# A change to a kernel

A Trainium2 kernel in Tile. Each change is traced through the code before it is run; then its result is given, and at the end why.

## The inputs

From the reference program:

~~~python
kernel_name = 'mk_adaln_ffn_d2_seqx_r4_bd91c2'
~~~

The reference program's inputs, by name, type and shape:

~~~text
x: float32 [128, 64, 1024]
cond_128: float32 [128, 128]
fside_S_0: float32 [64]
L0_cond_W0: float32 [128, 128]
L0_cond_b0: float32 [128]
L0_cond_W1: float32 [128, 128]
L0_cond_b1: float32 [128]
L0_cond_W2: float32 [128, 8]
L0_cond_b2: float32 [8]
L0_cond_weight: float32 [8, 64, 64, 1]
L0_cond_bias_k: float32 [8, 64]
L0_ffn_W_base: float32 [1024, 1024]
L0_ffn_b_base: float32 [1024]
L0_ffn_W_gate: float32 [8, 1024]
L0_ffn_W_thr: float32 [1, 1024]
L0_ffn_b_thr: float32 [1]
L0_ffn_A: float32 [8, 16, 1024]
L0_ffn_B: float32 [8, 1024, 16]
L1_cond_weight: float32 [64, 16, 9]
L1_cond_c_weight: float32 [64, 128]
L1_ffn_gate_w: float32 [8, 1024]
L1_ffn_base_w: float32 [1024, 1024]
L1_ffn_base_b: float32 [1024]
L1_ffn_lora_A: float32 [8, 16, 1024]
L1_ffn_lora_B: float32 [8, 1024, 16]
~~~

## The kernel

This version passes the check below. Parts that the changes do not touch are left out, as marked.

~~~python
# ... lines 1 to 3 stand in the diff
from concourse import mybir
from concourse.masks import make_identity
# ... lines 6 to 11 stand in the diff
AX = mybir.AxisListType
PSUM = bass.MemoryType.PSUM
DRAM = bass.MemoryType.DRAM
P = 128
H = 1024
KC = H // P
KH = KC // 2
NBLK = 64
NSUP = NBLK // 2
E = 8
ER = 128
NG = ER + 10
CUT = {
# ... lines 25 to 27 left out
NR = 292
NCOL = 2 * 290 + 2 * 292
PIECE = 73
@with_exitstack
def two_layers(
    ctx: ExitStack,
    tc: tile.TileContext,
# ... lines 35 to 41 stand in the diff
    lb0: bass.AP,
    toep: bass.AP,
    w1a: bass.AP,
    w1b: bass.AP,
    bias1: bass.AP,
    lb1: bass.AP,
    out: bass.AP,
):
    nc = tc.nc
# ... lines 51 to 56 stand in the diff
    res = ctx.enter_context(tc.tile_pool(name="res", bufs=2))
    ps_m = ctx.enter_context(tc.tile_pool(name="ps_m", bufs=2, space=PSUM))
    ps_c = ctx.enter_context(tc.tile_pool(name="ps_c", bufs=6, space=PSUM))
    def psm(name):
# ... lines 61 to 85 stand in the diff
            (0, P), (P, 2 * P), (2 * P, 3 * P), (3 * P, 3 * P + E), (3 * P + E, 3 * P + E + 64),
            (3 * P + E + 64, 3 * P + E + 65), (3 * P + E + 65, 3 * P + E + 66),
# ... lines 88 to 94 stand in the diff
    nc.gpsimd.iota(iota, pattern=[[1, E]], base=0, channel_multiplier=0, allow_small_or_imprecise_dtypes=True)
    diag = const.tile([P, 8, P], F32, name="diag", tag="toep")
    nc.gpsimd.memset(diag[:, 0:4], 0.0)
    nbthr = const.tile([P, 1], F32, name="nbthr")
    nc.vector.tensor_scalar_mul(nbthr, bthr_sb, -1.0)
    def xtile(name, slot):
        return xin.tile([P, 8 * (P + 1)], F32, name=name, tag=f"x{slot}")
    def load_x(i):
        t = xtile(f"x_{i}", i // 2 % 2)
        nc.sync.dma_start(out=t[:, 0:H], in_=x[i])
        return t[:, 0:H]
    def split(t, raw, c):
        nc.scalar.copy(t[:, 0, c], raw)
        nc.vector.tensor_sub(t[:, 1, c], raw, t[:, 0, c].bitcast(F32))
    class Weights:
        SUMS = {5: (0, 1), 6: (3, 5), 7: (3, 0), 4: (2, 6)}
# ... lines 111 to 157 stand in the diff
    class Ahead:
        def __init__(self):
            self.room = diag[:, 4:8].rearrange("p k c -> p (k c)")
            self.w = {
                (g, p): dram.tile([P, 2, KH * CUT[g][0]], F32, name=f"wd{g}{p}") for g in "ab" for p in (4, 5, 6, 7)
            }
            self.queue = []
            self.pair = 3
            self.steps = self.all()
        def slot(self, i, k=1):
            v = self.room[:, i * PIECE : (i + k) * PIECE]
            return v if k == 1 else v.rearrange("p (k c) -> p k c", k=k)
        def later(self, out, in_):
            self.queue.append((out, in_))
        def split(self, s, dst, c0, m):
            i = self.pair
            self.pair = 8 - i
            hi, lo = self.slot(i)[:, 0:m], self.slot(i + 1)[:, 0:m]
            nc.vector.tensor_copy(hi.bitcast(FR), s)
            nc.vector.tensor_sub(lo.bitcast(FR), s, hi)
            self.later(dst[:, :, c0 : c0 + m], self.slot(i, 2)[:, :, 0:m])
        def all(self):
            units = [(W, c) for W in (W1a, W1b) for c in range(0, KH * W.n, PIECE)]
            def load(i, u, q):
                if u < len(units):
                    W, c = units[u]
                    m = min(PIECE, KH * W.n - c)
                    self.later(self.slot(i)[:, 0:m], W.src[:, q, c : c + m])
            for i in range(3):
                load(i, 0, i)
            yield
            yield
            for u, (W, c) in enumerate(units):
                m = min(PIECE, KH * W.n - c)
                s0, s1, s2 = (self.slot(i)[:, 0:m] for i in range(3))
                nc.gpsimd.tensor_sub(s0, s1, s0)
                yield
                self.split(s0, self.w[W.g, 5], c, m)
                nc.gpsimd.tensor_sub(s1, s2, s1)
                nc.gpsimd.tensor_sub(s0, s2, s0)
                load(2, u, 3)
                yield
                self.split(s1, self.w[W.g, 7], c, m)
                load(1, u + 1, 1)
                yield
                self.split(s0, self.w[W.g, 6], c, m)
                nc.gpsimd.tensor_sub(s2, s2, s0)
                load(0, u + 1, 0)
                yield
                self.split(s2, self.w[W.g, 4], c, m)
                load(2, u + 1, 2)
                yield
        def step(self):
            for out_, in_ in self.queue:
# ... lines 212 to 219 stand in the diff
        nc.scalar.dma_start(out=t, in_=src.partition_broadcast(P))
        return t
    order = tc.manual_schedule()
    order.__enter__()
    def spin(name, n):
        t = psc(name)
        for _ in range(n):
            nc.tensor.matmul(t, lhsT=warm[:, 0:P], rhs=warm, start=True, stop=True)
    W0a = Weights(w0a, 0, "a")
# ... lines 229 to 312 stand in the diff
        def __init__(self, name):
            self.name = name
            self.op = {}
# ... lines 316 to 324 stand in the diff
            nc.scalar.copy(h, self.t[p])
            l = half.tile([P, KH, P], FR, name=f"l{p}_{self.name}", tag="l" + p)
            nc.vector.tensor_sub(l, self.t[p], h.bitcast(F32))
            self.op[p] = (h, l)
        def s1(self, eng=nc.gpsimd):
            self.new("S1")
            eng.tensor_add(self.t["S1"], self.t["A21"], self.t["A22"])
        def s2(self):
            self.t["S2"] = t = self.t["A11"]
            nc.vector.tensor_sub(t, self.t["S1"], t)
        def s3(self):
            self.t["S3"] = t = self.t["A21"]
            nc.vector.tensor_sub(t, self.t["A11"], t)
# ... lines 338 to 366 stand in the diff
        wt = w[p]
        for k in range(KH):
            for m, (lhs, rhs) in enumerate(((h, 0), (h, 1), (l, 0))):
                nc.tensor.matmul(
                    ps[:, 0:n], lhsT=lhs[:, k], rhs=wt[:, rhs, k],
                    start=first and k == 0 and m == 0, stop=k == KH - 1 and m == 2,
                    skip_group_check=not first,
                )
    class Nothing:
        def __getattr__(self, name):
            return lambda *_: None
    class Pair:
        def __init__(self, src, layer, Wa, Wb, B, gating):
            self.name = src.name
            self.src = src
            self.W, self.B = {"a": Wa, "b": Wb}, B
            self.gating = gating
            self.bank = {}
            self.r = {}
            self.hw = {}
# ... lines 387 to 392 left out
        def rtile(self, g, what, bufs=1):
# ... lines 394 to 398 left out
        def part(self, g, what):
            n = CUT[g][0]
            nc.vector.tensor_add(self.rtile(g, what), self.bank[g + "Y"][:, 0:n], self.r[g + "p1"][:, 0:n])
# ... lines 402 to 433 left out
        def moe(self, g, b):
            t, d = {"X": (0, 0), "Z": (0, 1), "V": (1, 0), "Y": (1, 1)}[b]
            n, _, off = CUT[g]
# ... lines 437 to 444 left out
        def add_resid(self, eng, dst, g, t, d, other=None):
# ... lines 446 to 453 left out
        def done(self, g, b):
# ... lines 455 to 457 left out
            if b == "X":
                self.rtile(g, "c11", 2)
                dst = self.r[g + "c11"]
                self.add_resid(nc.vector, dst, g, 0, 0, self.bank[g + "X"])
            else:
                dst = src = self.r[g + {"Z": "r1", "V": "r2", "Y": "p1"}[b]]
                if g + b == "bZ":
                    self.rtile(g, "c11", 2)
                    dst = self.r[g + "c11"]
                nc.vector.tensor_add(dst[:, o:m], self.bank[g + b][:, o:m], src[:, o:m])
            self.src.store(t, c0, c1, dst[:, o:m])
    def pieces(v, row, c0, c1):
        _, nrow, width = v.shape
# ... lines 471 to 485 left out
    def gate0(nm, g):
# ... lines 487 to 497 left out
        ad = small.tile([P, E], F32, name=f"ad_{nm}", tag="ad")
        nc.vector.tensor_scalar(ad, ex, er, th, ALU.mult, ALU.subtract)
        nc.vector.tensor_scalar_max(ad, ad, 0.0)
        ws = small.tile([P, 1], F32, name=f"ws_{nm}", tag="ws")
        nc.vector.tensor_reduce(ws, ad, AX.X, ALU.add)
        wz = small.tile([P, 1], F32, name=f"wz_{nm}", tag="wz")
        nc.vector.scalar_tensor_tensor(wz, ws, 0.0, ws, ALU.is_equal, ALU.add)
        nc.vector.reciprocal(wz, wz)
        w = small.tile([P, E], F32, name=f"w_{nm}", tag="wt")
        nc.vector.tensor_scalar(w, ad, wz, 2.0, ALU.mult, ALU.mult)
        return w
    class Source0(Tokens):
        def __init__(self, j):
            super().__init__(f"a{j}")
            self.rows = aggb
            self.j = j
            self.x = {}
            self.ab = {}
        def loads(self, after=None):
            for t in (1, 0):
                i = 2 * self.j + t
                self.x[t] = load_x(i)
            self.mixing()
# ... lines 521 to 529 stand in the diff
        def block(self, t, n):
            p = (("A11", "A12"), ("A21", "A22"))[t][n]
            self.new(p)
            m = psm(f"mx_{self.name}_{t}_{n}")
            xt = self.x[t]
            dg = diag[:, 2 * (self.j % 2) + t, :]
            for q in range(KH):
                k = KH * n + q
                nc.tensor.matmul(
                    m[:, q * P : (q + 1) * P], lhsT=xt[:, k * P : (k + 1) * P], rhs=dg, start=True, stop=True
                )
            nc.vector.tensor_add(
                self.t[p],
                m.rearrange("p (k c) -> p k c", k=KH),
                self.ab[t].unsqueeze(1).to_broadcast([P, KH, P]),
            )
        def plus(self, t):
            nc.gpsimd.tensor_add(self.x[t], self.x[t], bias0_sb)
# ... lines 548 to 556 left out
    def gate1(nm, g):
# ... lines 558 to 574 left out
        nc.vector.scalar_tensor_tensor(
            o2, iota, ix[:, 1:2], w2.to_broadcast([P, E]), ALU.is_equal, ALU.mult
        )
        w = small.tile([P, E], F32, name=f"w_{nm}", tag="wt")
        nc.vector.tensor_add(w, o1, o2)
        return w
    class Source1(Tokens):
        def __init__(self, j):
            super().__init__(f"b{j}")
            self.rows = ctxb
            self.j = j
            self.x = {}
            self.ab = {}
            self.r = {}
        def loads(self):
            for t in (1, 0):
                i = 2 * self.j + t
                xf = xtile(f"xc_{i}", 0)
                xc = xf.rearrange("p (s t) -> p s t", s=8)
                nc.gpsimd.memset(xc[0:64, :, 0:1], 0.0)
                nc.gpsimd.memset(xc[64:128, :, P : P + 1], 0.0)
                v = x1[i].rearrange("(g c) s t -> s c g t", c=16)
                for s in range(8):
# ... lines 598 to 603 stand in the diff
            for t in (0, 1):
                i = 2 * self.j + t
                r = xtile(f"xr_{i}", 1)
                rv = r[:, 0:H].rearrange("p (s t) -> p s t", s=8)
                nc.sync.dma_start(out=rv[:, 4:8], in_=x1[i][:, 0:4])
                nc.sync.dma_start(out=rv[:, 0:4], in_=x1[i][:, 4:8])
                self.r[t] = r[:, 0:H]
        def residual_plus(self):
            for t in (0, 1):
                nc.gpsimd.tensor_add(self.r[t], self.r[t], bias1_sb)
        def block(self, t, n):
            lo_, hi_ = (("A11", "A12"), ("A21", "A22"))[t]
            if n == 0:
                self.new(lo_)
                self.new(hi_)
            m = psm(f"cv_{self.name}_{t}_{n}")
            xc = self.x[t]
            for g in range(4):
                for j in range(2):
                    nc.tensor.matmul(
                        m[:, g * P : (g + 1) * P],
                        lhsT=xc[:, 4 * n + g, j : j + P],
                        rhs=toep_sb[:, g, j, :],
                        start=j == 0,
                        stop=j == 1,
                    )
            mv = m.rearrange("p (g q o) -> p g q o", g=4, q=8)
            bv = self.ab[t][:, 64 * n : 64 * n + 64].rearrange("p (g o) -> p g o", g=4).unsqueeze(2)
            for q0, p in ((0, lo_), (KH, hi_)):
                nc.vector.tensor_add(
                    self.t[p][:, :, 64 * n : 64 * n + 64].rearrange("p q (g o) -> p g q o", g=4),
                    mv[:, :, q0 : q0 + KH],
                    bv.to_broadcast([P, 4, KH, 16]),
                )
        def resid(self, t, c0, c1):
# ... lines 639 to 656 stand in the diff
        pr.prod("a", 6)
        pr.part("a", "r1")
        at("a6")
        pr.prod("a", 2)
        pr.gate(0)
        pr.src.residual_plus()
        at("a2")
        pr.prod("a", 7)
        pr.part("a", "r2")
        pr.rest("a")
        at("a7")
        pr.prod("a", 5)
        pr.both("a")
        at("a5")
        pr.prod("a", 4)
        pr.turn(0)
        pr.gate(1)
# ... lines 674 to 681 stand in the diff
        pr.prod("b", 4)
        nxt.block(1, 0)
        nxt.block(1, 1)
        nxt.load_ab(0)
        pr.turn(1)
        at("b4")
        pr.prod("b", 1)
        pr.keep("b")
        nxt.s1()
        nxt.parts("A22")
        for b in "VY":
            pr.moe("a", b)
            pr.done("a", b)
        at("b1")
        pr.prod("b", 6)
        pr.part("b", "r1")
        pr.rest("b")
        nxt.block(0, 0)
        nxt.block(0, 1)
        nxt.plus(1)
        at("b6")
        pr.prod("b", 2)
        nxt.parts("A11")
        nxt.s3()
        nxt.s2()
        at("b2")
        pr.prod("b", 7)
        pr.part("b", "r2")
        nxt.parts("S2")
        at("b7")
        pr.prod("b", 5)
        pr.both("b")
        nxt.plus(0)
        nxt.parts("A12")
        for b in "XV":
            pr.moe("b", b)
            pr.done("b", b)
        nxt.s4()
        at("b5")
        pr.prod("b", 3)
        nxt.parts("S3")
        for b in "YZ":
            pr.moe("b", b)
            pr.done("b", b)
        nxt.parts("S1")
        nxt.parts("S4")
# ... lines 728 to 872 stand in the diff
        src = nxt
    order.__exit__(None, None, None)
def _layout(a):
    import numpy as np
    f = {k: np.asarray(v) for k, v in a.items()}
    perm = np.arange(H).reshape(P, 8)[:, [4, 5, 6, 7, 0, 1, 2, 3]].T.reshape(-1)
    major = np.arange(H).reshape(P, 8).T.reshape(-1)
    def weights(base, low, gates, order, rows):
        bt = base.T[:, order]
        head = np.zeros((H, NG), np.float32)
        head[:, 0:ER] = low.reshape(ER, H).T
        n = ER
        for g in gates:
            head[:, n : n + g.shape[0]] = g.T
            n += g.shape[0]
        res = []
        for g in "ab":
            n, halves, _ = CUT[g]
            q = np.zeros((2, 2, P, KH, n), np.float32)
            for d, (o, c0, c1) in enumerate(halves):
                w = np.zeros((H, n), np.float32)
                if o:
# ... lines 895 to 904 stand in the diff
        for n, halves, off in CUT.values():
            for d, (o, c0, c1) in enumerate(halves):
                res[:, off + d * n + o : off + d * n + o + c1 - c0] = bt[:, c0:c1]
        return res
    w0 = weights(
        f["L0_ffn_W_base"], f["L0_ffn_A"], [f["L0_ffn_W_gate"], f["L0_ffn_W_thr"]], perm,
        lambda w: w.reshape(2, KH, P, -1).transpose(0, 2, 1, 3),
    )
    ident = np.arange(H)
    w1 = weights(
        f["L1_ffn_base_w"], f["L1_ffn_lora_A"], [f["L1_ffn_gate_w"]], ident,
        lambda w: w.reshape(P, 2, KH, -1).transpose(1, 0, 2, 3),
    )
    mw = f["L0_cond_weight"][..., 0]
    cw = f["L1_cond_weight"].reshape(4, 16, 16, 9)
    toep = np.zeros((8, 16, 4, 2, 8, 16), np.float32)
    for s in range(8):
        for j in range(2):
            for p in range(8):
                k = 8 * j + s - p
                if 0 <= k <= 8:
                    toep[s, :, :, j, p, :] = cw[:, :, :, k].transpose(2, 0, 1)
    d = {
        "x": f["x"].reshape(NBLK, P, H),
        "chain": np.concatenate(
            [
                f["cond_128"].T, f["L0_cond_W0"], f["L0_cond_W1"], f["L0_cond_W2"], f["L1_cond_c_weight"].T,
                f["L0_cond_b0"].reshape(P, 1), f["L0_cond_b1"].reshape(P, 1),
            ],
# ... lines 934 to 947 stand in the diff
    return {k: np.ascontiguousarray(v) for k, v in d.items()}
def kernel(**inputs):
    import concourse.bacc as bacc
    from concourse.bass_utils import run_bass_kernel_spmd as run
    nc = bacc.Bacc("TRN2", target_bir_lowering=False, num_devices=1)
    arrays, args = {}, []
    for name, a in _layout(inputs).items():
        arrays[f"in_{name}"] = a
        args.append(nc.dram_tensor(f"in_{name}", a.shape, mybir.dt.from_np(a.dtype), kind="ExternalInput").ap())
    args.append(nc.dram_tensor("out_0", (NBLK, P, H), F32, kind="ExternalOutput").ap())
    with tile.TileContext(nc) as tc:
        two_layers(tc, *args)
    r = run(nc, [arrays], core_ids=[0])
    return r.results[0]["out_0"].reshape(P, 64, H)
~~~

## The check

Each version is built for the chip and then run in the instruction-level simulator with its race detector on. The run must end, and the outputs must be finite and agree with the reference within bounds. A version can fail by a data race, a semaphore race, a deadlock, NaN or inf, wrong values, a read of memory that it has not written, or a refusal by the build. The simulator fills memory that was never written with NaN and refuses most reads of bytes that still belong to an earlier tile. Tile gives a tile its slot at its first write; tiles of one tag take their slots in the order in which the code first writes them, while other ready work may be reordered; a deadlock over slots is found when the kernel is built.

## Change 1, to the kernel above

~~~diff
--- before.py
+++ after.py
@@ -1,3 +1,4 @@
+import itertools
 from contextlib import ExitStack
 import concourse.bass as bass
 import concourse.tile as tile
@@ -6,6 +7,7 @@
 from concourse._compat import with_exitstack
 F32 = mybir.dt.float32
 FR = mybir.dt.float32r
+BF = mybir.dt.bfloat16
 U32 = mybir.dt.uint32
 AF = mybir.ActivationFunctionType
 ALU = mybir.AluOpType
@@ -35,7 +37,9 @@
     x: bass.AP,
     chain: bass.AP,
     rows: bass.AP,
-    mixwb: bass.AP,
+    mixi: bass.AP,
+    mixw: bass.AP,
+    mixb: bass.AP,
     w0a: bass.AP,
     w0b: bass.AP,
     bias0: bass.AP,
@@ -51,6 +55,7 @@
     const = ctx.enter_context(tc.tile_pool(name="const", bufs=1))
     dram = ctx.enter_context(tc.tile_pool(name="dram", bufs=1, space=DRAM))
     wa_pool = ctx.enter_context(tc.tile_pool(name="wa", bufs=1))
+    wb_pool = ctx.enter_context(tc.tile_pool(name="wb", bufs=1))
     xin = ctx.enter_context(tc.tile_pool(name="xin", bufs=2))
     half = ctx.enter_context(tc.tile_pool(name="half", bufs=1))
     small = ctx.enter_context(tc.tile_pool(name="small", bufs=2))
@@ -61,25 +66,34 @@
         return ps_m.tile([P, 512], F32, name=name, tag="m")
     def psc(name):
         return ps_c.tile([P, 512], F32, name=name, tag="c")
-    start = tc.tile_pool(name="start", bufs=1)
-    startup = start.__enter__()
-    warm = startup.tile([P, 512], mybir.dt.bfloat16, name="warm")
+    def room(pool, tag):
+        return pool.tile([P, 2, KH * CUT[tag[1]][0]], F32, name=f"room_{tag}_{next(serial)}", tag=tag)
+    serial = itertools.count()
+    warm = res.tile([P, 512], BF, name="warm", tag="c11", bufs=2)
     nc.vector.memset(warm, 0.0)
-    hot = startup.tile([P, 1], F32, name="hot")
+    scratch = const.tile([P, 2 * NCOL], F32, name="scratch", tag="lora")
+    taken = 0
+    def take(n):
+        nonlocal taken
+        taken += n
+        return scratch[:, taken - n : taken]
+    hot = take(1)
     nc.scalar.activation(hot, warm[:, 0:1], AF.Gelu)
-    chain_sb = startup.tile([P, 3 * P + E + 64 + 2], F32, name="chain_sb")
+    chain_sb = take(3 * P + E + 64 + 2)
     nc.sync.dma_start(out=chain_sb, in_=chain)
-    mixwb_sb = startup.tile([P, 64 * 65], F32, name="mixwb_sb")
-    nc.gpsimd.memset(mixwb_sb[:, 0 : 32 * 65], 0.0)
-    nc.vector.memset(mixwb_sb[:, 32 * 65 :], 0.0)
-    for q in range(4):
-        nc.sync.dma_start(out=mixwb_sb[0:E, q * 1040 : (q + 1) * 1040], in_=mixwb[:, q * 1040 : (q + 1) * 1040])
-    attT = startup.tile([P, P], F32, name="attT")
-    nc.vector.memset(attT, 0.0)
-    rows_sb = startup.tile([P, E + 64], F32, name="rows_sb")
+    rows_sb = take(E + 64)
     nc.scalar.dma_start(out=rows_sb, in_=rows[0 : E + 64].partition_broadcast(P))
     bthr_sb = const.tile([P, 1], F32, name="bthr_sb")
     nc.scalar.dma_start(out=bthr_sb, in_=rows[E + 64 :].partition_broadcast(P))
+    mixi_sb = take(E * 64)
+    nc.sync.dma_start(out=mixi_sb, in_=mixi)
+    mixw_sb = room(wb_pool, "wb2").rearrange("p a c -> p (a c)")[:, 0:2048].rearrange("p (a c) -> p a c", a=2)
+    nc.gpsimd.memset(mixw_sb, 0.0)
+    mixb_sb = take(64)
+    nc.vector.memset(mixb_sb, 0.0)
+    nc.sync.dma_start(out=mixb_sb[0:E], in_=mixb)
+    attT = take(P)
+    nc.vector.memset(attT, 0.0)
     cond_sb, cW0_sb, cW1_sb, cW2_sb, cwT_sb, cb0_sb, cb1_sb = (
         chain_sb[:, c0:c1]
         for c0, c1 in (
@@ -88,7 +102,6 @@
         )
     )
     cb2_sb, fs_sb = rows_sb[:, 0:E], rows_sb[:, E : E + 64]
-    mixw_sb, mixb_sb = mixwb_sb[:, 0 : 64 * 64], mixwb_sb[:, 64 * 64 :]
     ident = const.tile([P, P], F32, name="ident")
     make_identity(nc, ident)
     iota = const.tile([P, E], F32, name="iota")
@@ -111,47 +124,35 @@
         def __init__(self, src, layer, g):
             self.src, self.layer, self.g = src, layer, g
             self.n = CUT[g][0]
+            self.pool = wa_pool if g == "a" else wb_pool
             self.w = {}
             self.raw = {}
         def __getitem__(self, p):
             return self.w[p]
-        def alloc(self, pool, ps=range(1, 8)):
-            for p in ps:
-                self.w[p] = pool.tile(
-                    [P, 2, KH, self.n], FR, name=f"w{self.layer}{self.g}{p}", tag=f"w{self.g}{p}"
-                )
-        def load(self, ks, room, q0=0):
-            nq = room.shape[2]
-            for i, k in enumerate(ks):
-                nc.sync.dma_start(out=room[:, i], in_=self.src[k][:, q0 : q0 + nq])
-            for q in range(nq):
-                self.raw[(1, 0, 3, 2)[q0 + q], ks] = room[:, :, q]
-        def sum(self, p, ks, room=None, eng=nc.gpsimd):
+        def alloc(self, p):
+            self.w[p] = self.pool.tile(
+                [P, 2, KH, self.n], FR, name=f"w{self.layer}{self.g}{p}", tag=f"w{self.g}{p}"
+            )
+        def view(self, r):
+            return r[:, 0 : KH * self.n].rearrange("p (k c) -> p k c", k=KH)
+        def load(self, p, r, eng=nc.sync):
+            eng.dma_start(out=r[:, 0 : KH * self.n], in_=self.src[:, (1, 0, 3, 2).index(p)])
+            self.raw[p] = self.view(r)
+        def sum(self, p, r=None):
             a, b = self.SUMS[p]
-            if room is None:
-                room = self.raw[a if p == 4 else b, ks]
-            eng.tensor_sub(room, self.raw[a, ks], self.raw[b, ks])
-            self.raw[p, ks] = room
-        def move(self, p, ks, room):
-            nc.scalar.copy(room, self.raw[p, ks])
-            self.raw[p, ks] = room
-        def split(self, p, ks):
-            split(self.w[p], self.raw[p, ks], slice(ks[0], ks[-1] + 1))
+            r = self.raw[a if p in (4, 6) else b] if r is None else self.view(r)
+            nc.gpsimd.tensor_sub(r, self.raw[a], self.raw[b])
+            self.raw[p] = r
+        def split(self, p):
+            self.alloc(p)
+            for k in range(0, KH, 2):
+                split(self.w[p], self.raw[p][:, k : k + 2], slice(k, k + 2))
     class Lora:
         def __init__(self, src, name):
             self.src, self.name = src, name
-        def load(self):
-            self.t = const.tile([P, 2, NCOL], FR, name=self.name, tag="lora")
-            for g in "ab":
-                n, _, off = CUT[g]
-                for d in range(2):
-                    c = slice(off + d * n, off + d * n + n)
-                    r = res.tile([P, NR], F32, name=f"{self.name}{off}_{d}", tag="c11", bufs=2)
-                    nc.sync.dma_start(out=r[:, 0:n], in_=self.src[:, c])
-                    split(self.t, r[:, 0:n], c)
-        def load_at(self, room):
-            self.raw = room
-            nc.sync.dma_start(out=room, in_=self.src)
+        def load(self, r, eng=nc.sync):
+            self.raw = r[:, 0:NCOL]
+            eng.dma_start(out=self.raw, in_=self.src)
         def split(self):
             self.t = const.tile([P, 2, NCOL], FR, name=self.name, tag="lora")
             split(self.t, self.raw, slice(0, NCOL))
@@ -212,8 +213,8 @@
                 nc.scalar.dma_start(out=out_, in_=in_)
             self.queue = []
             next(self.steps, None)
-        def fetch(self, W, pool, p):
-            W.alloc(pool, (p,))
+        def fetch(self, W, p):
+            W.alloc(p)
             nc.gpsimd.dma_start(out=W[p], in_=self.w[W.g, p].rearrange("p h (k c) -> p h k c", k=KH))
     def bias_row(src, name):
         t = const.tile([P, H], F32, name=name, tag="bias")
@@ -229,84 +230,113 @@
     W0b = Weights(w0b, 0, "b")
     W1a = Weights(w1a, 1, "a")
     W1b = Weights(w1b, 1, "b")
-    W0a.alloc(wa_pool)
-    K01, K23 = (0, 1), (2, 3)
-    for ks in (K01, K23):
-        W0a.load(ks, startup.tile([P, 2, 4, W0a.n], F32, name=f"st0a{ks[0]}"))
-    xs = {t: load_x(t) for t in (1, 0)}
-    queue = [(p, ks) for p in (1, 2, 3, 6, 7, 5, 4) for ks in (K01, K23)]
-    def fill(n):
-        for _ in range(min(n, len(queue))):
-            W0a.split(*queue.pop(0))
+    B0 = Lora(lb0, "lora0")
+    B1 = Lora(lb1, "lora1")
+    r4, r1, r6, r5, r7 = (room(wb_pool, f"wb{p}") for p in (4, 1, 6, 5, 7))
+    xs = {}
+    W0a.load(1, r4[:, 0])
+    xs[1] = load_x(1)
+    W0a.load(0, r4[:, 1])
+    W0a.load(3, r1[:, 0])
+    xs[0] = load_x(0)
+    W0a.load(2, r1[:, 1])
+    for q in range(2):
+        nc.sync.dma_start(out=mixw_sb[0:E, q], in_=mixw[:, q * 1024 : (q + 1) * 1024])
+    W0b.load(1, r5[:, 0])
+    W0b.load(0, r5[:, 1])
+    W0b.load(3, r7[:, 0])
+    W0b.load(2, r7[:, 1])
+    B0.load(r6[:, 1])
+    bias0_sb = bias_row(bias0, "bias0_sb")
     spin("spin0", 8)
     hid = psm("hid0")
     nc.tensor.matmul(hid[:, 0:P], lhsT=cW0_sb, rhs=cond_sb, start=True, stop=True)
-    h1 = startup.tile([P, P], F32, name="h1")
+    h1 = take(P)
     nc.scalar.activation(h1, hid[:, 0:P], AF.Gelu, bias=cb0_sb)
     spin("spin1", 1)
     hid = psm("hid1")
     nc.tensor.matmul(hid[:, 0:P], lhsT=cW1_sb, rhs=h1, start=True, stop=True)
-    h2 = startup.tile([P, P], F32, name="h2")
+    h2 = take(P)
     nc.scalar.activation(h2, hid[:, 0:P], AF.Gelu, bias=cb1_sb)
     nc.scalar.activation(hot, h2[:, 0:1], AF.Exp)
     spin("spin2", 1)
     lg_ps = psm("lg_ps")
     nc.tensor.matmul(lg_ps[:, 0:E], lhsT=h2, rhs=cW2_sb, start=True, stop=True)
     spin("spin3", 6)
-    lg = startup.tile([P, E], F32, name="lg")
+    sel = take(2 * P).rearrange("p (t b c) -> p t b c", t=2, b=2)
+    nc.vector.tensor_copy(
+        sel, ident[:, 0:4].rearrange("p (t b) -> p t b", t=2).unsqueeze(3).to_broadcast([P, 2, 2, 64])
+    )
+    lg = take(E)
     nc.vector.tensor_add(lg, lg_ps[:, 0:E], cb2_sb)
-    nmx = startup.tile([P, 1], F32, name="nmx0")
+    nmx = take(1)
     nc.vector.tensor_reduce(nmx, lg, AX.X, ALU.max, negate=True)
-    fill(1)
-    att = startup.tile([P, E], F32, name="att")
-    asum = startup.tile([P, 1], F32, name="asum")
+    att, asum = take(E), take(1)
     nc.scalar.activation(att, lg, AF.Exp, bias=nmx, accum_out=asum)
-    arec = startup.tile([P, 1], F32, name="arec")
+    arec = take(1)
     nc.vector.reciprocal(arec, asum)
     nc.vector.tensor_scalar_mul(att, att, arec)
-    fill(1)
+    bc_ps = psm("bc_ps")
+    for t in range(2):
+        nc.tensor.matmul(
+            bc_ps[:, t * E : (t + 1) * E], lhsT=sel[:, t].rearrange("p b c -> p (b c)"), rhs=att,
+            start=True, stop=True,
+        )
     at_ps = psm("at_ps")
     nc.tensor.transpose(at_ps[0:E, 0:P], att, ident)
+    bc = take(2 * E)
+    nc.vector.tensor_copy(bc, bc_ps[:, 0 : 2 * E])
     nc.vector.tensor_copy(attT[0:E], at_ps[0:E, 0:P])
-    spin("spin4", 2)
+    W0a.split(1)
+    def first_mix(t):
+        acc = take(64)
+        m = mixi_sb.rearrange("p (e o) -> p e o", e=E)
+        for e in range(E):
+            s = bc[:, t * E + e : t * E + e + 1]
+            if e == 0:
+                nc.vector.tensor_scalar_mul(acc, m[:, e], s)
+                continue
+            for r0, r1_, dst in (
+                ((0, P, acc),)
+                if e < E - 1
+                else ((0, 64, diag[0:64, t, 0:64]), (64, P, diag[64:P, t, 64:P]))
+            ):
+                nc.vector.scalar_tensor_tensor(
+                    dst, m[r0:r1_, e], s[r0:r1_], acc[r0:r1_], ALU.mult, ALU.add
+                )
+    ab0 = take(2 * P)
     ab_ps = psm("ab_ps")
-    nc.tensor.matmul(ab_ps[:, 0:64], lhsT=attT, rhs=mixb_sb, start=True, stop=True)
-    ab = startup.tile([P, 64], F32, name="ab")
-    nc.vector.tensor_copy(ab, ab_ps[:, 0:64])
+    for b in range(4):
+        nc.tensor.matmul(
+            ab_ps[:, b * 64 : b * 64 + 64], lhsT=attT[:, b : b + 1].to_broadcast([P, P]), rhs=mixb_sb,
+            start=True, stop=True,
+        )
+    nc.tensor.matmul(ab_ps[:, 256:320], lhsT=attT, rhs=mixb_sb, start=True, stop=True)
+    nc.tensor.matmul(ab_ps[:, 320:384], lhsT=cond_sb, rhs=cwT_sb, start=True, stop=True)
+    first_mix(1)
+    nc.vector.tensor_copy(ab0, ab_ps[:, 0:256])
+    first_mix(0)
+    ab, cx = take(64), take(64)
+    nc.vector.tensor_copy(ab, ab_ps[:, 256:320])
+    nc.vector.tensor_add(cx, ab_ps[:, 320:384], fs_sb)
     aggb = dram.tile([NBLK, P], F32, name="aggb")
     nc.scalar.dma_start(out=aggb.rearrange("n (b o) -> (n b) o", b=2), in_=ab)
-    for ks in (K01, K23):
-        W0a.sum(5, ks)
-        W0a.sum(6, ks, startup.tile([P, 2, W0a.n], F32, name=f"ts0a{ks[0]}"))
-    agg = startup.tile([P, 64, 64], F32, name="agg")
-    av = agg.rearrange("b i o -> b (i o)")
-    for q in range(8):
-        mp = psc(f"mp_{q}")
-        nc.tensor.matmul(mp, lhsT=attT, rhs=mixw_sb[:, q * 512 : (q + 1) * 512], start=True, stop=True)
-        if q % 2:
-            nc.vector.tensor_copy(av[:, q * 512 : (q + 1) * 512], mp)
-        else:
-            nc.scalar.copy(av[:, q * 512 : (q + 1) * 512], mp)
-        if q % 2:
-            fill(1)
-    cx_ps = psm("cx_ps")
-    nc.tensor.matmul(cx_ps[:, 0:64], lhsT=cond_sb, rhs=cwT_sb, start=True, stop=True)
-    spin("spin5", 8)
-    cx = startup.tile([P, 64], F32, name="cx")
-    nc.vector.tensor_add(cx, cx_ps[:, 0:64], fs_sb)
     ctxb = dram.tile([NBLK, P], F32, name="ctxb")
-    for t in (1, 0):
-        for b in range(2):
-            nc.sync.dma_start(
-                out=diag[64 * b : 64 * b + 64, t, 64 * b : 64 * b + 64], in_=agg[2 * t + b : 2 * t + b + 1]
-            )
+    nc.scalar.dma_start(out=ctxb.rearrange("n (b o) -> (n b) o", b=2), in_=cx)
+    for p in (5, 6, 7):
+        W0a.sum(p, r6[:, 0] if p == 6 else None)
     aggd = dram.tile([P, 64, 64], F32, name="aggd")
-    nc.sync.dma_start(out=aggd, in_=agg)
-    nc.scalar.dma_start(out=ctxb.rearrange("n (b o) -> (n b) o", b=2), in_=cx)
-    for p in (7, 4):
-        for ks in (K01, K23):
-            W0a.sum(p, ks)
-    fill(4)
+    agg = room(wb_pool, "wb3").rearrange("p a c -> p (a c)")[:, 0:2048].rearrange("p (a c) -> p a c", a=2)
+    def mixing(q):
+        for h in range(2):
+            mp = psm(f"mp_{q}_{h}")
+            nc.tensor.matmul(mp, lhsT=attT, rhs=mixw_sb[:, q % 2, h * 512 : h * 512 + 512], start=True, stop=True)
+            nc.scalar.copy(agg[:, q % 2, h * 512 : h * 512 + 512], mp)
+        nc.sync.dma_start(
+            out=aggd.rearrange("b i o -> b (i o)")[:, q * 1024 : (q + 1) * 1024], in_=agg[:, q % 2]
+        )
+        if q < 2:
+            nc.sync.dma_start(out=mixw_sb[0:E, q], in_=mixw[:, (q + 2) * 1024 : (q + 3) * 1024])
     x1 = [dram.tile([P, KC, P], F32, name=f"x1_{i}", tag=f"x1_{i}") for i in range(NBLK)]
     SLOT = {"A21": "ta", "A22": "tb", "A12": "tb", "S1": "tc", "A11": "td"}
     class Tokens:
@@ -316,9 +346,9 @@
             self.t = {}
         def new(self, p):
             self.t[p] = half.tile([P, KH, P], F32, name=f"{p}_{self.name}", tag=SLOT[p])
-        def load_ab(self, t, pool=None):
+        def load_ab(self, t):
             i = 2 * self.j + t
-            self.ab[t] = (pool or res).tile([P, P], F32, name=f"ab{t}_{self.name}", tag=f"ab{t if pool else 0}", bufs=1)
+            self.ab[t] = res.tile([P, P], F32, name=f"ab{t}_{self.name}", tag="ab", bufs=1)
             nc.sync.dma_start(out=self.ab[t], in_=self.rows[i].partition_broadcast(P))
         def parts(self, p):
             h = half.tile([P, KH, P], FR, name=f"h{p}_{self.name}", tag="h" + p)
@@ -338,29 +368,6 @@
         def s4(self):
             self.t["S4"] = t = self.t["A12"]
             nc.vector.tensor_sub(t, t, self.t["S2"])
-        def all(self, fill):
-            self.block(0, 0)
-            self.parts("A11")
-            self.block(1, 0)
-            self.block(1, 1)
-            self.s1(nc.vector)
-            self.parts("A22")
-            self.s3()
-            self.s2()
-            self.parts("S2")
-            self.block(0, 1)
-            fill(1)
-            self.parts("A12")
-            fill(1)
-            self.s4()
-            self.parts("S3")
-            fill(1)
-            self.parts("S1")
-            fill(1)
-            self.parts("S4")
-            fill(10)
-            self.plus(1)
-            self.plus(0)
     LEFT = {1: "A11", 2: "A12", 3: "S4", 4: "A22", 5: "S1", 6: "S2", 7: "S3"}
     def prod(p, ps, tok, w, n, first):
         h, l = tok.op[LEFT[p]]
@@ -521,9 +528,6 @@
         def mixing(self):
             for t in (1, 0):
                 i = 2 * self.j + t
-                if self.j == 0:
-                    self.load_ab(t, startup)
-                    continue
                 dg = diag[:, 2 * (self.j % 2) + t, :]
                 for b in range(2):
                     nc.sync.dma_start(out=dg[64 * b : 64 * b + 64, 64 * b : 64 * b + 64], in_=aggd[2 * i + b])
@@ -598,6 +602,8 @@
                     o = 1 if s < 4 else 0
                     nc.sync.dma_start(out=xc[16 * s : 16 * s + 16, :, o : o + P], in_=v[s])
                 self.x[t] = xc
+                if t and not self.j:
+                    nc.sync.dma_start(out=toep_sb, in_=toep)
         def plus(self, t):
             pass
         def residual(self):
@@ -639,18 +645,17 @@
             return pieces(self.r[t].rearrange("p (s t) -> p t s", s=8), lambda u: u, c0, c1)
         def store(self, t, c0, c1, src):
             nc.sync.dma_start(out=out[2 * self.j + t][:, c0:c1], in_=src)
-    def run_pair(pr, nxt, steps=None, late=False):
+    def run_pair(pr, nxt, steps=None):
         steps = steps or {}
         def at(place):
             for f in steps.get(place, ()):
                 f()
         def loads():
+            nxt.load_ab(1)
             nxt.loads()
-            nxt.load_ab(1)
         pr.src.residual()
         at("a0")
-        if not late:
-            loads()
+        loads()
         pr.prod("a", 1)
         pr.keep("a")
         at("a1")
@@ -674,8 +679,6 @@
         at("a4")
         pr.prod("a", 3)
         at("a3")
-        if late:
-            loads()
         for b in "XZ":
             pr.moe("a", b)
             pr.done("a", b)
@@ -728,145 +731,97 @@
         at("b3")
     src = Source0(0)
     src.x = xs
-    src.mixing()
-    bias0_sb = bias_row(bias0, "bias0_sb")
-    src.all(fill)
-    B0 = Lora(lb0, "lora0")
-    B0.load()
-    start.__exit__(None, None, None)
-    wb_pool = ctx.enter_context(tc.tile_pool(name="wb", bufs=1))
-    K0, K1, K2, K3 = ((k,) for k in range(KH))
-    class Second:
-        def __init__(self, W, slot):
-            self.W, self.slot = W, slot
-        def spare(self, t):
-            r = half.tile([P, KH * P], F32, name=f"st{self.W.layer}{t}{len(self.W.raw)}", tag=t)
-            return r[:, 0 : self.W.n].unsqueeze(1)
-        def load0(self):
-            W = self.W
-            for ks in (K0, K1):
-                t = xtile(f"st{W.layer}{ks[0]}", self.slot)
-                W.load(ks, t[:, 0 : 3 * W.n].rearrange("p (k q c) -> p k q c", k=1, q=3))
-        def load1(self):
-            W = self.W
-            self.own = wb_pool.tile([P, 2, 4, W.n], F32, name=f"st{W.layer}w", tag="wb5")
-            W.load(K23, self.own[:, :, 0:2])
-            W.load(K23, self.own[:, :, 2:3], 3)
-            for ks, t, q in ((K0, "tc", 3), (K1, "td", 3), (K2, "ta", 2), (K3, "tb", 2)):
-                W.load(ks, self.spare(t).unsqueeze(1), q)
-        def sums0(self):
-            W = self.W
-            for i, ks in enumerate((K0, K1)):
-                W.sum(5, ks, self.own[:, i, 3:4])
-                t = res.tile([P, NR], F32, name=f"ws{W.layer}{i}", tag="c11", bufs=2)
-                W.sum(6, ks, t[:, 0 : W.n].unsqueeze(1))
-                W.sum(7, ks)
-        def raws0(self):
-            W = self.W
-            for p in (2, 1, 3):
-                for ks in (K0, K1):
-                    W.split(p, ks)
-            for ks in (K0, K1):
-                W.sum(4, ks, eng=nc.vector)
-        def rest0(self):
-            W = self.W
-            for p in (6, 7, 4):
-                for ks in (K0, K1):
-                    W.split(p, ks)
-            for ks, t in ((K0, "tc"), (K1, "td")):
-                W.move(5, ks, self.spare(t))
-        def raws1(self):
-            W = self.W
-            W.split(1, K23)
-            W.sum(5, K23)
-            W.split(2, K23)
-            for i, ks in enumerate((K2, K3)):
-                W.split(3, ks)
-                for p in (0, 1, 2, 5):
-                    W.raw[p, ks] = W.raw[p, K23][:, i : i + 1]
-                t = res.tile([P, NR], F32, name=f"ws{W.layer}{i + 2}", tag="c11", bufs=2)
-                W.sum(6, ks, t[:, 0 : W.n].unsqueeze(1))
-                W.sum(4, ks)
-                W.sum(7, ks)
-        def rest1(self):
-            W = self.W
-            for ks, t in ((K2, "ta"), (K3, "tb")):
-                W.move(5, ks, self.spare(t))
-            for p in (6, 4, 7):
-                for ks in (K2, K3):
-                    W.split(p, ks)
-            W.alloc(wb_pool, (5,))
-            for ks in (K0, K1, K2, K3):
-                W.split(5, ks)
-    two0 = Second(W0b, 1)
-    two0.load0()
+    src.ab = {t: ab0[:, t * P : (t + 1) * P] for t in range(2)}
+    src.block(1, 0)
+    src.block(1, 1)
+    src.s1(nc.vector)
+    src.block(0, 0)
+    src.parts("A11")
+    mixing(0)
+    src.s3()
+    src.s2()
+    src.parts("S2")
+    W0a.split(6)
+    src.block(0, 1)
+    src.parts("A12")
+    W0a.split(2)
+    W0a.sum(4)
+    def step(*fs):
+        return [lambda: [f() for f in fs]]
+    def spare():
+        W = W0b
+        rooms = [half.tile([P, KH * P], F32, name=f"room_{t}", tag=t) for t in ("ta", "tb", "tc", "td")]
+        for k, r in enumerate(rooms):
+            nc.scalar.copy(r[:, 0 : W.n], W.raw[5][:, k])
+        W.raw[5] = rooms
+    def split5():
+        W = W0b
+        W.alloc(5)
+        for k in range(KH):
+            split(W[5], W.raw[5][k][:, 0 : W.n], k)
+    def part(W, p):
+        return lambda: W.split(p)
+    def total(W, p):
+        return lambda: W.sum(p)
+    def left(p):
+        return lambda: src0.parts(p)
+    src0 = src
     steps0 = {
-        "a0": [lambda: W0b.alloc(wb_pool, (1, 2, 3, 4, 6, 7)), two0.load1, two0.sums0],
-        "a1": [two0.raws0],
-        "a6": [two0.rest0],
-        "a2": [two0.raws1],
-        "a7": [two0.rest1],
+        "a1": step(lambda: mixing(1), left("S3"), part(W0a, 7), part(W0b, 1), total(W0b, 5)),
+        "a6": step(lambda: mixing(2), left("S1"), part(W0a, 5), part(W0b, 3), total(W0b, 7), total(W0b, 6)),
+        "a2": step(
+            lambda: mixing(3), left("A22"), part(W0a, 4), part(W0b, 2), total(W0b, 4),
+            lambda: src0.plus(1), lambda: src0.plus(0),
+        ),
+        "a7": step(src0.s4, left("S4"), part(W0a, 3), B0.split),
+        "a4": step(part(W0b, 4)),
+        "a3": step(spare, part(W0b, 6), part(W0b, 7), split5),
     }
-    B1 = Lora(lb1, "lora1")
     ahead = Ahead()
-    class Change:
-        def __init__(self):
-            self.raw = {}
-        def load(self, pool, tag, *ws):
-            room = pool.tile([P, 2, KH * CUT[tag[1]][0]], F32, name=f"st_{tag}", tag=tag)
-            for i, (W, p) in enumerate(ws):
-                r = room[:, i, 0 : KH * W.n].rearrange("p (k c) -> p k c", k=KH)
-                nc.sync.dma_start(
-                    out=r, in_=W.src[:, {1: 0, 3: 2, 2: 3}[p]].rearrange("p (k c) -> p k c", k=KH)
-                )
-                self.raw[W.g, p] = r
-        def split(self, W, p):
-            W.alloc(wa_pool if W is W1a else wb_pool, (p,))
-            for k in (0, 2):
-                nc.scalar.copy(W[p][:, 0, k : k + 2], self.raw[W.g, p][:, k : k + 2])
-                nc.vector.tensor_sub(
-                    W[p][:, 1, k : k + 2], self.raw[W.g, p][:, k : k + 2], W[p][:, 0, k : k + 2].bitcast(F32)
-                )
-        def fetch(self, W, p):
-            ahead.fetch(W, wa_pool if W is W1a else wb_pool, p)
-    change = Change()
-    def do(name, *args):
-        return lambda: getattr(change, name)(*args)
-    def load_lora():
-        room = wb_pool.tile([P, 2, KH * NR], F32, name="st_lora1", tag="wb7")
-        B1.load_at(room[:, 0, 0:NCOL])
-    steps_mid = {k: [ahead.step] for k in ("a6", "a2", "a5", "b1", "b6", "b7")}
+    rooms = {}
+    def load(W, p, tag, i=0):
+        def go():
+            if i == 0:
+                rooms[tag] = room(W0a.pool if tag[1] == "a" else W0b.pool, tag)
+            r = rooms[tag][:, i]
+            (B1.load(r, nc.scalar) if W is B1 else W.load(p, r, nc.scalar))
+        return go
+    def fetch(W, p):
+        return lambda: ahead.fetch(W, p)
+    def load_bias():
+        nonlocal bias1_sb
+        bias1_sb = bias_row(bias1, "bias1_sb")
+    bias1_sb = None
+    steps_mid = {k: [ahead.step] for k in ('a6', 'a2', 'a5', 'b4', 'b1', 'b6')}
     steps_last = {
-        "a1": [do("load", wa_pool, "wa1", (W1a, 2), (W1a, 3))],
-        "a2": [do("fetch", W1a, 6)],
-        "a7": [do("split", W1a, 2)],
-        "a5": [do("fetch", W1a, 7)],
-        "a3": [do("fetch", W1a, 5), do("split", W1a, 3)],
-        "b4": [do("load", wb_pool, "wb4", (W1a, 1), (W1b, 1)), do("fetch", W1a, 4)],
-        "b1": [do("split", W1a, 1)],
-        "b6": [do("load", wb_pool, "wb6", (W1b, 2), (W1b, 3))],
-        "b2": [do("split", W1b, 1)],
-        "b7": [do("fetch", W1b, 4)],
-        "b5": [load_lora],
-        "b3": [do("split", W1b, 2)],
+        "a1": step(load(W1a, 2, "wa1")),
+        "a6": step(load(W1a, 3, "wa1", 1)),
+        "a5": step(part(W1a, 2)),
+        "a4": step(fetch(W1a, 6)),
+        "a3": step(fetch(W1a, 7), part(W1a, 3), load_bias),
+        "b4": step(load(W1a, 1, "wb4")),
+        "b6": step(load(W1b, 1, "wb4", 1), part(W1a, 1), fetch(W1a, 5)),
+        "b2": step(fetch(W1a, 4), load(W1b, 2, "wb6")),
+        "b7": step(part(W1b, 1), load(W1b, 3, "wb6", 1)),
+        "b5": step(load(B1, 0, "wb7")),
+        "b3": step(part(W1b, 2)),
     }
     steps1 = {
-        "a1": [do("split", W1b, 3)],
-        "a6": [B1.split, do("fetch", W1b, 6)],
-        "a2": [do("fetch", W1b, 5)],
-        "a5": [do("fetch", W1b, 7)],
+        "a1": step(fetch(W1b, 4), part(W1b, 3)),
+        "a6": step(B1.split),
+        "a7": step(fetch(W1b, 6)),
+        "a4": step(fetch(W1b, 5)),
+        "a3": step(fetch(W1b, 7)),
     }
     for j in range(NSUP):
         last_ = j == NSUP - 1
         if last_:
             toep_sb = const.tile([P, 4, 2, P], F32, name="toep_sb", tag="toep")
-            nc.sync.dma_start(out=toep_sb, in_=toep)
         nxt = Source1(0) if last_ else Source0(j + 1)
         run_pair(
-            Pair(src, 0, W0a, W0b, B0, gate0), nxt, steps_last if last_ else steps_mid if j else steps0, j == 0
+            Pair(src, 0, W0a, W0b, B0, gate0), nxt, steps_last if last_ else steps_mid if j else steps0
         )
         src = nxt
-    bias1_sb = bias_row(bias1, "bias1_sb")
     for j in range(NSUP):
         nxt = Source1(j + 1) if j + 1 < NSUP else Nothing()
         run_pair(Pair(src, 1, W1a, W1b, B1, gate1), nxt, None if j else steps1)
@@ -895,10 +850,8 @@
                     w[:, 0:o] = head
                 w[:, o : o + c1 - c0] = bt[:, c0:c1]
                 q[:, d] = rows(w)
-            res.append(q.reshape(4, P, KH, n)[[0, 1, 3, 2]].transpose(2, 1, 0, 3))
+            res.append(q.reshape(4, P, KH * n)[[0, 1, 3, 2]].transpose(1, 0, 2))
         return res
-    def wide(q):
-        return q.transpose(1, 2, 0, 3).reshape(P, 4, -1)
     def lora(b, order):
         bt = b.transpose(0, 2, 1).reshape(ER, H)[:, order]
         res = np.zeros((ER, NCOL), np.float32)
@@ -934,14 +887,16 @@
             axis=1,
         ),
         "rows": np.concatenate([f["L0_cond_b2"], f["fside_S_0"], f["L0_ffn_b_thr"]]),
-        "mixwb": np.concatenate([mw.transpose(0, 2, 1).reshape(E, 64 * 64), f["L0_cond_bias_k"]], axis=1),
+        "mixi": np.concatenate([mw.transpose(2, 0, 1).reshape(64, E * 64)] * 2),
+        "mixw": mw.transpose(0, 2, 1).reshape(E, 64 * 64),
+        "mixb": f["L0_cond_bias_k"],
         "w0a": w0[0],
         "w0b": w0[1],
         "bias0": f["L0_ffn_b_base"],
         "lb0": lora(f["L0_ffn_B"], perm),
         "toep": toep.reshape(P, 4, 2, P),
-        "w1a": wide(w1[0]),
-        "w1b": wide(w1[1]),
+        "w1a": w1[0],
+        "w1b": w1[1],
         "bias1": f["L1_ffn_base_b"][major],
         "lb1": lora(f["L1_ffn_lora_B"], ident),
     }
~~~

### Trace

1. The diff in order.
- Imports gain `itertools` and BF. Arguments `mixi`, `mixw`, `mixb` replace `mixwb`. `wb_pool` opens at the start.
- The `start` pool goes. `room()` hands out raw tiles under weight tags; `scratch` (tag "lora") is carved by `take`; `warm` takes tag "c11".
- `Weights` loads whole products into rooms. `split` now calls `alloc` itself. `Lora.load` takes a room.
- The startup sequence is rewritten: `sel`/`bc`, `first_mix`, `ab0`, and `mixing(q)` in four quarters through `mixw_sb` (wb2) and `agg` (wb3).
- `load_ab` uses one tag "ab". `Tokens.all` is removed. `Source0.mixing` loses its j==0 branch. `toep` is loaded inside `Source1.loads`.
- `run_pair` loses `late`. `steps0`, `steps_mid`, `steps_last` and `steps1` are rewritten. The host layouts change to match.

2. Does `scratch` hold every `take`? It has 2*NCOL = 2*1164 = 2328 columns. The sum is 1+458+72+512+64+128 = 1235, then h1 and h2 to 1491, sel 256 to 1747, lg, nmx, att, asum, arec to 1766, bc to 1782, ab0 to 2038, two acc to 2166, ab and cx to 2294. It fits.

3. Are `first_mix` and its operands right? `sel[p,t,b,c] = ident[p,2t+b]`, so the matmul gives `bc` partition 64b+c the value att[2t+b, e]. `mixi` is mw.transpose(2,0,1), rows i and columns (e,o), stacked twice. For e=7 the results go to `diag[0:64, t, 0:64]` and `diag[64:P, t, 64:P]`, which is the block pattern that the DMA from aggd used to write. The inputs of each DVE instruction start in one quadrant. `make_identity` stands before `sel`. The values hold.

4. Is `ab0` right? `lhsT=attT[:, b:b+1].to_broadcast([P, P])` gives every output partition the bias of batch b. Columns 128t to 128t+127 hold batches 2t and 2t+1, as row t of aggb does. Rows E..127 of `mixb_sb` and `attT` are memset. PSUM use ends at column 384, within one 2 KiB bank. This closes.

5. Do the rooms fit? The old `Change.load` put W1a in a wb4 room, so n_a ≤ n_b; with NCOL = 2*290+2*292 that gives 290 and 292. A wb room half is 4*292 = 1168 columns, against 1164 for lora. `mixw_sb` and `agg` need 2048 of 2336 columns. This closes.

6. Sums on W0a: p=5 overwrites raw[1] after `W0a.split(1)`; p=6 writes r6[:, 0]; p=7 overwrites raw[0]; p=4 overwrites raw[2] after `W0a.split(2)`. Each raw operand is still present when it is read.

7. Token slots: `SLOT` gives both "A22" and "A12" the tag "tb", and `half` has bufs=1. The new startup runs `src.block(1, 1)` (writes A22), `src.s1`, then `src.block(0, 1)`, where `new("A12")` takes "tb", then `src.parts("A12")`. Is A22 finished by then? The removed `all` ran `self.parts("A22")` before `block(0, 1)`. The new code runs `left("A22")` in `steps0["a2"]`, after prod 1, prod 6 and prod 2. So the first write of A12 needs the release of A22, and that release follows a ScalarE copy and a VectorE subtraction traced much later. `parts("A12")` puts a copy and a subtraction that need A12 ahead of them on the same two engines. In traced order this is a cycle: A12 add → A22 release → `left("A22")` → `parts("A12")` → A12 add.

8. Can other order break that cycle? The body is inside `order = tc.manual_schedule()`, whose name points to the written order on each engine. ScalarE and VectorE are strict FIFO, as the Trainium skill states on its TensorE page, so an instruction issued behind `parts("A12")` cannot pass it. If ready work were pulled forward, `left("A22")` has its inputs early and the cycle would open. The definition is not printed, so this point stays less than certain.

9. W0b slots in the first pair. `r1` is the room of tag wb1, with `W0a.load(3, r1[:, 0])` and `W0a.load(2, r1[:, 1])`. At "a1" `part(W0b, 1)` allocates tag wb1. The late readers of r1 are `part(W0a, 4)` at "a2" (raw[4] lies in raw[2]'s room) and `part(W0a, 3)` at "a7". The copies into the new wb1 wait for ScalarE and VectorE work traced behind them on those queues. This is a second cycle of the same kind. `sum(5)` reads raw[0] and raw[1], not r1; the late readers are products 4 and 3 only, and the cycle stands.

10. wb3: `agg` lives there, and `part(W0b, 3)` runs at "a6", while `mixing(3)` at "a2" still does `nc.scalar.copy(agg[:, 1, ...], mp)`. W0b[3] waits for the release of agg, which comes after a ScalarE copy traced behind W0b[3]'s own copy. A third cycle. wb2 is in order: `mixing(3)` precedes `part(W0b, 2)` inside "a2". wb6 and lora are in order too: `B0.split` at "a7" precedes wb6 at "a3", and `mixing(3)` reads `attT` before `B0.split`.

11. The aggd read. `run_pair` calls `loads()` after "a0" for every pair; for j=0, `Source0(1).loads` runs `self.mixing()`, which reads `aggd[2 * i + b]` for rows 4 to 7, all 4096 columns. `mixing(0)` alone has run then and wrote columns 0 to 1023; `mixing(1)`, `(2)` and `(3)` come at "a1", "a6", "a2". The former `late` call stood after "a3". So 3072 columns are read before anything has written them, and no dependency reaches forward to later writes. This would be a read of unwritten DRAM if the program ran.

12. The remaining steps: `steps_last` writes wa1 after prod 1, wa2 after prod 2, wb4 after b4 and wb7 after b7. `bias1_sb` is assigned at "a3" through nonlocal before layer 1 reads it. `toep` is loaded in `Source1(0).loads`, after `toep_sb` is created and before the first block. These close.

13. Weighing: steps 7, 9 and 10 are three slot cycles in traced order, and step 11 is a read of unwritten data on any schedule that runs. The slot cycles are met first, since they are found at the build. The forecast is a deadlock over slots, with "tb" the earliest; if the scheduler pulled the later splits forward, the unwritten aggd columns would follow.

Verdict before the run: it deadlocks (chance of passing: 3 in 100).

### Result

The version deadlocked.

~~~text
DeadlockException: Deadlock detected!
Tile mp_1_1_380 (needed by I-381, InstMatmult from kernel.py::333) is waiting for a slot of tag 'm' of pool 'ps_m' (bufs=2); all of that tag's slots are held by mp_1_0_377, mx_a0_0_1_328.
Tile A12_a0_327 (needed by I-333, InstTensorTensor from kernel.py::545) is waiting for a slot of tag 'tb' of pool 'half' (bufs=1); all of that tag's slots are held by A22_a0_288.
If the tiles on a line above must be live at the same time, raise bufs= for their tag or give some of them another tag.
  line 913, in kernel: with tile.TileContext(nc) as tc:
~~~

## Trying a fix

Step 7 found it: A12_a0_327 (I-333) waits for tag 'tb', held by A22_a0_288; mp_1_1_380 (I-381) waits behind mx_a0_0_1_328, whose reader is I-333. A22 must be split before A12. Steps 9, 10 and 11 require an early release of wb1 and all mixing before `loads()`.

~~~diff
--- before.py
+++ after.py
@@ -233,5 +233,5 @@
     B0 = Lora(lb0, "lora0")
     B1 = Lora(lb1, "lora1")
-    r4, r1, r6, r5, r7 = (room(wb_pool, f"wb{p}") for p in (4, 1, 6, 5, 7))
+    r4, r1, r6, r5, r7 = (room(wb_pool, f"wb{p}") for p in (4, 6, 1, 5, 7))
     xs = {}
     W0a.load(1, r4[:, 0])
@@ -736,4 +736,5 @@
     src.block(1, 1)
     src.s1(nc.vector)
+    src.parts("A22")
     src.block(0, 0)
     src.parts("A11")
@@ -768,11 +769,12 @@
     src0 = src
     steps0 = {
-        "a1": step(lambda: mixing(1), left("S3"), part(W0a, 7), part(W0b, 1), total(W0b, 5)),
-        "a6": step(lambda: mixing(2), left("S1"), part(W0a, 5), part(W0b, 3), total(W0b, 7), total(W0b, 6)),
+        "a0": step(lambda: mixing(1), lambda: mixing(2), lambda: mixing(3)),
+        "a1": step(left("S3"), part(W0a, 7), B0.split, part(W0b, 1), total(W0b, 5)),
+        "a6": step(left("S1"), part(W0a, 5), part(W0b, 3), total(W0b, 7), total(W0b, 6)),
         "a2": step(
-            lambda: mixing(3), left("A22"), part(W0a, 4), part(W0b, 2), total(W0b, 4),
+            part(W0a, 4), part(W0b, 2), total(W0b, 4),
             lambda: src0.plus(1), lambda: src0.plus(0),
         ),
-        "a7": step(src0.s4, left("S4"), part(W0a, 3), B0.split),
+        "a7": step(src0.s4, left("S4"), part(W0a, 3)),
         "a4": step(part(W0b, 4)),
         "a3": step(spare, part(W0b, 6), part(W0b, 7), split5),
~~~

A22 is split before A12 claims tb. The wb1 room now holds only product 6 and lora0, both consumed before W0b[1]; the wb6 room is last read at a7, before W0b[6] at a3. Mixing at a0 fills aggd before the loads and frees wb2, wb3 and scratch before their successors. No tile grows. An unprinted user of scratch, or a space or race fault hidden behind the deadlock, remains possible, but a pass is likelier. Chance of passing: 79 in 100.

The patched version passed the check.

The run confirms that the three hunks together end the deadlock and pass; none was run alone, and the patched version was not run on a chip. It cures the fault, giving up the deferred A22 split and the spread of `mixing(1)` to `mixing(3)` over the products. "require ... all mixing before `loads()`" is too strong: `agg` could use another room and the first `diag` loads could come later, after `mixing(3)`.

## Why change 1 failed

The rule is that of a tag with `bufs=1`: a new tile's first write waits for the old tile's last use, so no such use may be queued behind work that needs the new tile. It comes from `SLOT`, which gives A22 and A12 one tag. Before the change, `self.parts("A22")` stood ahead of `self.block(0, 1)` in the removed `all`.

On a chip. The build stops while the instructions are being ordered, so no program exists and nothing reaches a chip.

The trace in hindsight. Step 7 decided it and holds. One clause of step 3 is off: for the first pair the removed code wrote those blocks of `diag` by DMA from the SBUF tile `agg`, not from aggd. The block pattern is the same, so the conclusion stands. Recounted: the `take` sum is 2294 of 2328 columns, a wb room half is 1168 against 1164, and 4096 - 1024 leaves 3072 aggd columns.

Step 8 rested on the name `manual_schedule`, whose definition is not printed; the result settles its doubt for this build, since the deferred A22 split was not pulled forward. The wb1 and wb3 cycles of steps 9 and 10 and the early aggd read of step 11 were not run by themselves. The patched version has none of them: the wb1 room is consumed before `part(W0b, 1)`, and the last three `mixing` calls stand at "a0", ahead of `loads()` and of `part(W0b, 3)`.

To carry over. When a change defers a tile's last readers to a later step, list every later first write under the same tag, and check that with `bufs=1` no reader of the old tile is traced behind work on its engine that needs the new one, directly or through waits on other engines.
